# A change to a kernel

A Trainium2 kernel in raw Bass. Each change is traced through the code before it is run; then its result is given, and at the end why.

## The inputs

From the reference program:

~~~python
kernel_name = 'mk_decoder_preln_d2_seqx_r8_a7f19c'
~~~

The reference program's inputs, by name, type and shape:

~~~text
x: float32 [16, 128, 128]
ctx_1024: float32 [16, 77, 128]
mask_BxS2_bf1: bool [16, 77]
mask_BxS2_ik0: int32 [16, 77]
L0_attn_t_k: float32 [128, 128]
L0_attn_t_v: float32 [128, 128]
L0_attn_t_q: float32 [128, 128]
L0_attn_W1: float32 [32, 128]
L0_attn_b1: float32 [32]
L0_attn_W2: float32 [128, 32]
L0_attn_b2: float32 [128]
L0_xattn_Wq: float32 [128, 128]
L0_xattn_Wk: float32 [128, 128]
L0_xattn_Wv: float32 [128, 128]
L0_xattn_Wo: float32 [128, 128]
L0_xattn_bo: float32 [128]
L0_xattn_g1: float32 [128]
L0_xattn_b1: float32 [128]
L0_xattn_g2: float32 [128]
L0_xattn_b2: float32 [128]
L0_ffn_W_router: float32 [128, 8]
L0_ffn_b_router: float32 [8]
L0_ffn_W1: float32 [8, 128, 512]
L0_ffn_b1: float32 [8, 512]
L0_ffn_W2: float32 [8, 512, 128]
L0_ffn_b2: float32 [8, 128]
L1_attn_Wq: float32 [128, 128]
L1_attn_Wk: float32 [64, 128]
L1_attn_Wv: float32 [64, 128]
L1_attn_Wo: float32 [128, 128]
L1_attn_bo: float32 [128]
L1_xattn_Wq: float32 [128, 128]
L1_xattn_bq: float32 [128]
L1_xattn_Wk: float32 [128, 128]
L1_xattn_bk: float32 [128]
L1_xattn_Wv: float32 [128, 128]
L1_xattn_bv: float32 [128]
L1_ffn_gate_w: float32 [8, 128]
L1_ffn_w1: float32 [8, 512, 128]
L1_ffn_b1: float32 [8, 512]
L1_ffn_w2: float32 [8, 128, 512]
L1_ffn_b2: float32 [8, 128]
~~~

## The kernel

This version passes the check below. Parts that the changes do not touch are left out, as marked.

~~~python
import concourse.bass as bass
from concourse import mybir
from contextlib import ExitStack
F32 = mybir.dt.float32
F32R = mybir.dt.float32r
BF16 = mybir.dt.bfloat16
I32 = mybir.dt.int32
U32 = mybir.dt.uint32
U8 = mybir.dt.uint8
ALU = mybir.AluOpType
ACT = mybir.ActivationFunctionType
AX = mybir.AxisListType
NB = 16
P = 128
TC = 77
NH = 16
DH = P // NH
NG = 4
HG = NH // NG
# ... lines 20 to 23 left out
NE = 8
# ... lines 25 to 31 left out
GROUPS = (5, 5, 4, 2)
# ... lines 33 to 47 left out
SQUARES = ["ident", "tk", "tv", "tq",
           "x0_q", "x0_k", "x0_v", "x0_o", "s1_q", "s1_o", "x1_q", "x1_k", "x1_v"]
HALVES = ["s1_k", "s1_v"]
COLS = ["x0_g1", "x0_b1", "x0_g2", "x0_b2", "x1_bq", "x1_bk"]
ROWS = ["s1_o", "x1_v"]
def wait(eng, sem, value):
    if isinstance(value, int) and value <= 0:
        return
    eng.wait_ge(sem, value)
class Steps:
    def __init__(self, eng, sem, b, per):
        self.eng, self.sem, self.base, self.per, self.n = eng, sem, b * per, per, 0
    def done(self, ins):
        self.n += 1
        assert self.n <= self.per
        ins.then_inc(self.sem, 1)
        self.eng.wait_ge(self.sem, self.base + self.n)
    def end(self):
        assert self.n == self.per, (self.n, self.per)
def staggered(stages):
    rounds = [lag if isinstance(lag, dict) else dict(enumerate(lag if isinstance(lag, list) else [b + lag for b in range(NB)])) for lag, _ in stages]
    ends = [r for of in rounds for r in of.values()]
    for k in range(min(ends), max(ends) + 1):
        for of, (_, stage) in zip(rounds, stages):
            for b, r in of.items():
                if r == k:
                    stage(b, b % 2)
def scatter_rounds():
    rounds = []
    for b in range(NB):
        known = min(e for e in GROUP_END if e >= b) + 7
        rounds.append(max(known, rounds[-1] + 1 if rounds and known < NB + 4 else known))
# ... lines 80 to 91 stand in the diff
    return [([r + FIRST_SCATTER for r in SCATTER_ROUND] if name == "scat" else lag, stages[name]) for lag, name in table]
def later(stages):
    def shifted(lag):
        if isinstance(lag, list):
            return [r + NB + 1 for r in lag]
        return {of: r + NB + 1 for of, r in lag.items()} if isinstance(lag, dict) else lag + NB + 1
    return [(shifted(lag), stage) for lag, stage in stages]
FIRST_SCATTER = 2
def carve(whole):
    used = 0
    def tile(*shape):
        nonlocal used
        n = 1
        for d in shape:
            n *= d
        part = whole[:, used:used + n]
        used += n
        assert used <= whole.shape[1], used
        if len(shape) == 2:
            part = part.rearrange("p (a b) -> p a b", b=shape[1])
        elif len(shape) == 3:
            part = part.rearrange("p (a b c) -> p a b c", b=shape[1], c=shape[2])
        return part
    return tile
def build(nc, t, out):
    ctx = ExitStack()
    with ctx:
        def sb(name, shape, dt=F32):
            return ctx.enter_context(nc.sbuf_tensor(name, shape, dt))
        def sem(name):
            return ctx.enter_context(nc.semaphore(name))
        x = sb("x", [P, NB, P])
        sq = sb("sq", [P, len(SQUARES), P])
        half = sb("half", [P, len(HALVES), NH, DH])
# ... lines 126 to 131 left out
        alibi = sb("alibi", [P, NH, P], BF16)
# ... lines 133 to 138 left out
        for kv in context:
            own = carve(kv)
# ... lines 141 to 159 left out
        m["before"] = sb("before", [P, P], BF16)
# ... lines 161 to 166 left out
        m["scan_w2T"] = sb("scan_w2T", [P, P])
        m["scan_w2"] = sb("scan_w2", [P, HID])
        m["scan_b1c"] = sb("scan_b1c", [HID, 1])
        m["scan_b1r"] = sb("scan_b1r", [P, HID])
        m["mask_0"] = sb("mask_0", [P, NB, TC], BF16)
        m["mask_1"] = sb("mask_1", [P, NB, TC], BF16)
        m["countdown"] = sb("countdown", [P, NE])
        m["mk_0"] = sb("mk_0", [NB, TC], BF16)
        m["mk_1"] = sb("mk_1", [NB, 3, TC], BF16)
        room_v = sb("room_v", [P, 2 * NH * STRIP])
        m["v_s1"] = carve(room_v)(2, NH, STRIP)
        m["scan_work"] = scan_work(carve(room_v))
        m["scan_sems"] = {n: sem("t_" + n) for n in SCAN_SEMS}
        m["masks_made"] = sem("masks_made")
        m["c1"] = {n: sem("c1_" + n) for n in ("k", "v", "read", "spread")}
        loaded_scan = sem("loaded_scan")
        loaded_mask = sem("loaded_mask")
        masks_placed = sem("masks_placed")
        loaded_context = sem("loaded_context")
        loaded_rest = sem("loaded_rest")
        stored = sem("stored")
        m.update(masks_placed=masks_placed, loaded_scan=loaded_scan, loaded_mask=loaded_mask,
                 loaded_context=loaded_context, loaded_rest=loaded_rest, stored=stored)
        m["pack_loaded"] = sem("pack_loaded")
        m["blanked"] = [sem(f"blanked_{q}") for q in range(2)]
        m["scattered"] = [sem(f"scattered_{q}") for q in range(2)]
        m["table_ready"] = [sem(f"table_{q}") for q in range(2)]
        m["gap_ready"] = [sem(f"gap_{q}") for q in range(2)]
        m["y_loaded"] = [[sem(f"y_loaded_{q}_{g}") for g in range(len(RETURN[q]))] for q in range(2)]
# ... lines 196 to 202 stand in the diff
                m[n] = own(NB, P)
# ... lines 204 to 209 stand in the diff
            ("centre", (2, 1)), ("xn", (2, P)), ("xT", (P,)), ("qT", (2, P)), ("top", (NH,)), ("inv", (P,)), ("oT", (P,)))}
        own = carve(context[0])
        m["f_work"] = [own(*shape) for shape in ((NW, PACK), (NX, 1 + P), (2, FC, P), (NY, P))]
        m["xT_f"] = sb("xT_f", [P, 2, P])
        m["f_small"] = [sb(n, [P, NB]) for n in ("egap", "den")]
        m["to_row"] = sb("to_row", [P, NY, 1], U32)
        m["x_sems"] = {n: sem("x_" + n) for n in X_SEMS + ROUTE_SEMS}
        m["own_sems"] = {n: sem("s1_" + n) for n in X_SEMS + OWN_SEMS}
        m["f_sems"] = {n: sem("f_" + n) for n in EXPERT_SEMS}
        m["x_loaded"] = [sem(f"x_loaded{u}") for u in range(NX)]
        m["y_stored"] = [sem(f"y_stored{u}") for u in range(NY)]
        m["p_s"] = ctx.enter_context(nc.psum_tensor("p_s", [P, NG, 512], F32))
        m["p_pT"] = ctx.enter_context(nc.psum_tensor("p_pT", [P, 2, 512], F32))
        m["p_in"] = ctx.enter_context(nc.psum_tensor("p_in", [P, 512], F32))
        m["p_o"] = ctx.enter_context(nc.psum_tensor("p_o", [P, 512], F32))
        ts = scan(nc, m)
        x0 = attention(nc, m, "x0", TC, mask="mask_0", mask_rows=1, exp_scale=1.0, sel=1, q=0)
        s1 = attention(nc, m, "s1", P, mask=None, mask_rows=0, exp_scale=1.0 / SQRT_DH, sel=0)
        x1 = attention(nc, m, "x1", TC, mask="mask_1", mask_rows=3, exp_scale=1.0, sel=1, q=1)
        c1 = second_context(nc, m)
        f0 = experts(nc, m, 0, None)
        f1 = experts(nc, m, 1, out)
        with nc.Block() as block:
            @block.sync
            def _(sp):
                sp.wait_ge(m["masks_made"], MASK_STEPS)
                for g in range(NG):
                    r0 = STRIP * g
                    sp.dma_start(m["mask_0"][r0:r0 + 1, :, :].rearrange("a b k -> a (b k)"), m["mk_0"][:, :]).then_inc(m["masks_placed"], 16)
                    for r in range(3):
                        sp.dma_start(m["mask_1"][r0 + r:r0 + r + 1, :, :].rearrange("a b k -> a (b k)"),
                                     m["mk_1"][:, r, :]).then_inc(m["masks_placed"], 16)
                for q in range(2):
                    sp.dma_start(m["xs"][q].rearrange("(a r) d -> a (r d)", a=P), t["blank"].rearrange("(a r) d -> a (r d)", a=P)).then_inc(m["blanked"][q], 16)
                f0["sync"](sp)
                sp.wait_ge(m["f_sems"]["ws"], TILES)
                for e in range(NE):
                    sp.dma_start(m["pack"][:, e, :], t["pack_1"][e]).then_inc(m["pack_loaded"], 16)
                f1["sync"](sp)
            @block.gpsimd
            def _(pool):
                pool.wait_ge(m["loaded_rest"], 16 * m["n_rest"])
                nc.gpsimd.memset(m["x_work"]["prob"][:, :, NH * KM:], 0.0).then_inc(m["x_sems"]["set_up"], 1)
                nc.gpsimd.tensor_copy(m["send"][:, :, :, 0], m["token"][:, :, :]).then_inc(m["x_sems"]["set_up"], 1)
                pool.wait_ge(m["x_sems"]["set_up"], 2)
                staggered(rotation(FIRST_POOL, {**ts["gpsimd"](pool), **x0["gpsimd"](pool)}))
                pool.wait_ge(m["scan_sems"]["added"], NB)
                nc.gpsimd.memset(m["v_s1"][:, :, :, :], 0.0).then_inc(m["own_sems"]["set_up"], 1)
                f0["gpsimd"](pool)
                pool.wait_ge(m["c1"]["read"], 3 * (NB // 4))
                staggered(s1["gpsimd"](pool) + later(x1["gpsimd"](pool)))
                f1["gpsimd"](pool)
            @block.vector
            def _(dve):
# ... lines 264 to 271 stand in the diff
                f1["vector"](dve)
            @block.scalar
            def _(act):
                staggered(rotation(FIRST_ACT, {**ts["scalar"](act), **x0["scalar"](act), "c1": c1["scalar"](act)}))
                f0["scalar"](act)
                staggered(s1["scalar"](act) + later(x1["scalar"](act)))
                f1["scalar"](act)
            @block.tensor
# ... lines 280 to 288 stand in the diff
                f1["tensor"](pe)
def prelude(nc, t, m):
    x = m["x"]
    eye, ones = m["eye"], m["ones"]
    GS = 4
    ctx = ExitStack()
    with ctx:
        def sb(name, shape, dt=F32):
            return ctx.enter_context(nc.sbuf_tensor(name, shape, dt))
        def ps(name, c):
            return c.enter_context(nc.psum_tensor(name, [P, 512], F32))
        sems = []
        def sem(name):
            sems.append(nc.alloc_semaphore(name=name))
            return sems[-1]
        def flat(tile, g):
            return tile[:, GS * g:GS * (g + 1), :].rearrange("p b d -> p (b d)")
        w1T, w2T, w2, b1c, b1r = (m[k] for k in ("scan_w1T", "scan_w2T", "scan_w2", "scan_b1c", "scan_b1r"))
        z, zT, qT, e0T = (m[n] for n in ("z", "zT", "qT", "e0T"))
        tkv = sb("tkv", [P, P])
        stats = sb("stats", [P, GS, 6])
        mv = sb("mv", [P, NB, 2])
        var = sb("var", [P, NB])
        rstd = sb("rstd", [P, NB])
        set_pool, tkv_ready = sem("scan_set_pool"), sem("tkv_ready")
        loaded_x = [sem(f"loaded_x{g}") for g in range(NB // GS)]
        loaded_squares, loaded_c = sem("loaded_squares"), sem("loaded_c")
        v_zero = sem("v_zero")
        counted, centred, rstd_ready, normed = sem("s_counted"), sem("s_centred"), sem("s_rstd"), sem("s_normed")
        turned, xnT_sb = sem("s_turned"), sem("s_xnT_sb")
# ... lines 319 to 325 left out
        with ExitStack() as pctx:
            def csb(name, shape):
                return pctx.enter_context(nc.sbuf_tensor(name, shape, F32))
# ... lines 329 to 341 left out
            p_k, p_v, p_r = p_zT, [p_qT, p_e0T], [p_z, p_q[0]]
            GC = GS * TC
            def count(dve, src, st, mv_, s_counted, s_centred, g):
# ... lines 345 to 362 left out
            with nc.Block() as block:
                @block.sync
                def _(sp):
# ... lines 366 to 387 left out
                    lr = m["loaded_rest"]
                    rest = [(m["ctx_k"][1][:, :, :], t["ctxT"]), (m["bo_x0"][:, :], t["top_rows"][:, 0:P]),
                            (m["bo_s1"][:, :], t["rows"][ROWS.index("s1_o"):ROWS.index("s1_o") + 1, :].to_broadcast([P, P]))]
                    rest.append((m["bo_x1"][:, :], t["rows"][ROWS.index("x1_v"):ROWS.index("x1_v") + 1, :].to_broadcast([P, P])))
# ... lines 392 to 407 left out
                    m["n_rest"] = len(rest)
# ... lines 409 to 411 left out
                def _(pool):
# ... lines 413 to 419 left out
                    set_up = m["scan_sems"]["set_up"]
# ... lines 421 to 431 left out
                def _(dve):
# ... lines 433 to 438 left out
                    for g in groups:
                        dve.wait_ge(loaded_x[g], 16)
                        count(dve, *of_x, g)
# ... lines 442 to 448 left out
                    for g in groups:
                        count(dve, *of_c, g)
# ... lines 451 to 457 left out
                    for g in groups:
                        dve.wait_ge(v_ready, g + 1)
                        keep_values(nc, m, 0, g, p_v[g % 2], p_r[g % 2], v_kept)
# ... lines 461 to 463 left out
                def _(act):
                    def copy(s, done, to, bank, g):
                        act.wait_ge(s, g + 1)
                        nc.scalar.activation(to, bank, ACT.Copy).then_inc(done, 1)
                    def copy_x(g):
                        copy(turned, xnT_sb, flat(xnT, g), p_x[g % 2][:, :], g)
                    def copy_cT(g):
                        act.wait_ge(c_turned, g + 1)
                        nc.scalar.activation(flat(cnT, g), p_x[g % 2][:, 0:GC], ACT.Identity,
                                             bias=m["col"]("x0_b2"), scale=m["col"]("x0_g2")).then_inc(cT_sb, 1)
# ... lines 474 to 482 left out
                    def spread_cT(g):
                        act.wait_ge(cT_sb, g + 1)
                        wait(act, v_ready, g - 1)
                        for to, keys in spread(firsts[:, g % 2], lasts[:, g % 2], cnT, g):
                            nc.scalar.activation(to, keys, ACT.Copy).then_inc(c_spread, 1)
                    copy_cT(0)
                    spread_cT(0)
                    for g in groups:
# ... lines 491 to 493 left out
                        copy(k_ready, k_sb, flat(m["ctx_k"][0], g), p_k[:, 0:GC], g)
                @block.tensor
                def _(pe):
# ... lines 497 to 525 left out
                        mm(p_e0T[:, :], tkv[:, :], flat(xnT, g), start=True, stop=True).then_inc(e0T_ready, 1)
                        pe.wait_ge(zT_sb, g + 1)
                        wait(pe, z_sb, g)
                        for j in range(GS):
                            last = nc.tensor.transpose(p_z[:, P * j:P * (j + 1)], zT[:, GS * g + j, :], eye)
                        last.then_inc(z_ready, 1)
                        pe.wait_ge(qT_sb, g + 1)
                        wait(pe, q_added, g - 1)
                        for j in range(GS):
                            last = nc.tensor.transpose(p_q[g % 2][:, P * j:P * (j + 1)], qT[:, GS * g + j, :], eye)
                        last.then_inc(q_ready, 1)
                    pe.wait_ge(m["loaded_context"], 16 * CONTEXT_LOADS)
                    turn_c(0)
                    for g in groups:
                        if g + 1 < len(groups):
                            turn_c(g + 1)
                        pe.wait_ge(cT_sb, g + 1)
                        if g == 0:
                            pe.wait_ge(zT_sb, len(groups))
                            pe.wait_ge(qT_sb, len(groups))
                            pe.wait_ge(z_sb, len(groups))
                        elif g == 1:
                            pe.wait_ge(e0T_sb, len(groups))
                            pe.wait_ge(q_added, len(groups))
                        wait(pe, k_sb, g)
                        mm(p_k[:, 0:GC], m["w"]("x0_k"), flat(cnT, g), start=True, stop=True).then_inc(k_ready, 1)
                        wait(pe, v_kept, 2 * (g - 1))
                        pe.wait_ge(c_spread, 2 * (g + 1))
                        values(p_v[g % 2], p_r[g % 2], mm, firsts[:, g % 2], lasts[:, g % 2], m["w"]("x0_v")).then_inc(v_ready, 1)
        nc.clear_and_free_semaphores(sems)
# ... lines 556 to 590 stand in the diff
    return dict(tensor=tensor, vector=vector, scalar=scalar)
def spread(first, last, keysT, g):
    GS = 4
    keys = keysT[:, GS * g:GS * (g + 1), :]
    for to, at, n in ((first, 0, KM), (last, TC - KR, KR)):
        yield (to.rearrange("p b (r k) -> p b r k", k=n), keys[:, :, at:at + n].unsqueeze(2).to_broadcast([P, GS, P // n, n]))
def values(p_v, p_r, mm, first, last, wv):
    for j in range(4):
        of = slice(P * j, P * (j + 1))
        mm(p_v[:, of], first[:, j, :], wv, start=True, stop=True)
        ins = mm(p_r[:, of], last[:, j, :], wv, start=True, stop=True)
    return ins
def keep_values(nc, m, q, g, p_v, p_r, done):
    GS = 4
    strips = m["ctx_v"][q][:, GS * g:GS * (g + 1), :].rearrange("k b (n r d) -> k (b n) r d", r=4, d=2 * DH)
    nc.vector.tensor_tensor(strips[:, :, 0:4:3, :], p_v[:, :].rearrange("k (n r d) -> k n r d", r=2, d=2 * DH),
                            m["keep_v"][:, :].unsqueeze(1).unsqueeze(1).to_broadcast([P, GS * NG, 2, 2 * DH]),
                            ALU.mult).then_inc(done, 1)
    nc.vector.tensor_tensor(m["ctx_vr"][q][:, GS * g:GS * (g + 1), :].rearrange("k b (n d) -> k (b n) d", d=8 * DH),
                            p_r[:, :].rearrange("k (n d) -> k n d", d=8 * DH),
                            m["keep_vr"][:, :].unsqueeze(1).to_broadcast([P, 2 * GS, 8 * DH]), ALU.mult).then_inc(done, 1)
SCAN_SEMS = ("set_up", "acts", "a", "a_sb", "sq", "th", "hT", "h", "slope", "num", "eT", "eT_sb", "e", "e_sb", "dh", "da", "g1", "g2", "g1b", "g2b",
             "b1_new", "w2T_new", "w1_new", "w2_new", "aq", "hqT", "out", "added", "zero", "safe", "den", "strips_scored")
def scan_work(own):
    return {n: own(*shape[1:])[0:shape[0]] for n, shape in (
        ("hT", [P, P]), ("hqT", [P, P]), ("h", [P, HID + 1]), ("a", [P, HID]), ("a2", [P, HID]), ("th", [P, HID]), ("zero", [P, HID]),
        ("safe", [P, HID]), ("den", [P, HID]), ("num", [P, 2, HID]), ("slope", [P, HID]), ("eT", [P, P]), ("e", [P, P]), ("da", [P, HID]))}
def scan(nc, m):
    x, eye, ones = m["x"], m["eye"], m["ones"]
    z, zT, qT, e0T = (m[n] for n in ("z", "zT", "qT", "e0T"))
    w1T, w2T, w2, b1c, b1r = (m[k] for k in ("scan_w1T", "scan_w2T", "scan_w2", "scan_b1c", "scan_b1r"))
    hT, hqT, h, a, a2, th, zero, safe, den, num, slope, eT, e, da = (
        m["scan_work"][n] for n in ("hT", "hqT", "h", "a", "a2", "th", "zero", "safe", "den", "num", "slope", "eT", "e", "da"))
    chain, side = m["p_s"][:, 3, :], m["p_pT"][:, 1, :]
# ... lines 625 to 628 left out
    s = m["scan_sems"]
    (set_up, acts_ready, a_ready, a_sb, sq_ready, th_ready, hT_ready, h_ready, slope_done, num_done, eT_ready, eT_sb, e_ready, e_sb, dh_ready,
     da_ready, g1_ready, g2_ready, g1b_ready, g2b_ready, b1_new, w2T_new, w1_new, w2_new, aq_ready, hqT_ready, out_ready, added, a_zero, a_safe, den_done) = (
        s[n] for n in SCAN_SEMS[:-1])
    q_sb, lg_sb, res_done = (m["x_sems"][n] for n in ("q_sb", "lg_sb", "res_done"))
# ... lines 634 to 648 left out
    def vector(dve):
        def w2n(b, p):
# ... lines 651 to 654 left out
        def eTa(b, p):
            dve.wait_ge(eT_ready, b + 1)
            wait(dve, e_ready, b)
            nc.vector.tensor_tensor(eT, p_eT, e0T[:, b, :], ALU.add).then_inc(eT_sb, 1)
        def slope2(b, p):
            dve.wait_ge(den_done, 2 * (b + 1))
            nc.vector.reciprocal(den, den).then_inc(slope_done, 1)
        def slope3(b, p):
# ... lines 663 to 670 left out
        def to_da(b, p):
# ... lines 672 to 674 left out
            nc.vector.tensor_tensor(da, p_dh, slope, ALU.mult).then_inc(da_ready, 1)
        def w1n(b, p):
            dve.wait_ge(g1_ready, b + 1)
            wait(dve, aq_ready, b)
            nc.vector.scalar_tensor_tensor(w1T[:, :], g_w1T, -GRAD, w1T[:, :], ALU.mult, ALU.add).then_inc(w1_new, 1)
        def b1n(b, p):
            dve.wait_ge(g1b_ready, b + 1)
            wait(dve, hqT_ready, b)
            for w_, g_ in ((b1r[0:1, :], g_b1r), (b1c[:, :], g_b1c)):
                nc.vector.scalar_tensor_tensor(w_, g_, -GRAD, w_, ALU.mult, ALU.add).then_inc(b1_new, 1)
        def w2Tn(b, p):
# ... lines 686 to 688 left out
            nc.vector.scalar_tensor_tensor(w2T[0:HID + 1, :], g_w2T, -GRAD, w2T[0:HID + 1, :], ALU.mult, ALU.add).then_inc(w2T_new, 1)
# ... lines 690 to 692 left out
        return dict(w2n=w2n, eTa=eTa, slope2=slope2, slope3=slope3, da=to_da, w1n=w1n, b1n=b1n, w2Tn=w2Tn, comb=add_out)
    def scalar(act):
        def to_hT(b, p):
# ... lines 696 to 700 left out
            wait(act, b1_new, 2 * b)
            nc.scalar.activation(hT[0:HID, :], p_aT, ACT.Gelu, bias=b1c[:, 0:1]).then_inc(hT_ready, 1)
        def copy_a(b, p):
# ... lines 704 to 706 left out
            nc.scalar.activation(a2, p_a, ACT.Square, scale=0.5).then_inc(sq_ready, 1)
# ... lines 708 to 713 left out
        def to_hqT(b, p):
            act.wait_ge(aq_ready, b + 1)
            act.wait_ge(b1_new, 2 * (b + 1))
# ... lines 717 to 723 left out
    def tensor(pe):
        mm = nc.tensor.matmul
        def to_aT(b, p):
# ... lines 727 to 729 left out
            wait(pe, w1_new, b)
            mm(p_aT, w1T[:, :], zT[:, b, :], start=True, stop=True).then_inc(acts_ready, 1)
        def to_a(b, p):
            wait(pe, w1_new, b)
            wait(pe, w2T_new, b)
            wait(pe, b1_new, 2 * b)
# ... lines 736 to 742 left out
        def to_eT(b, p):
            pe.wait_ge(hT_ready, b + 1)
            wait(pe, w2T_new, b)
            mm(p_eT, w2T[:, :], hT, start=True, stop=True).then_inc(eT_ready, 1)
        def to_dh(b, p):
            pe.wait_ge(eT_sb, b + 1)
            wait(pe, w2_new, b)
            mm(p_dh, eT, w2[:, :], start=True, stop=True).then_inc(dh_ready, 1)
        def turn_e(b, p):
            pe.wait_ge(eT_sb, b + 1)
            pe.wait_ge(sq_ready, b + 1)
            wait(pe, w2_new, b)
            nc.tensor.transpose(p_e, eT, eye).then_inc(e_ready, 1)
        def grad_w1(b, p):
            pe.wait_ge(da_ready, b + 1)
            mm(g_w1T, z[:, b, :], da, start=True, stop=True).then_inc(g1_ready, 1)
        def grad_b1(b, p):
            pe.wait_ge(da_ready, b + 1)
            pe.wait_ge(e_sb, b + 1)
            mm(g_b1c, da, ones[:, 0:1], start=True, stop=True)
            mm(g_b1r, ones[:, 0:1], da, start=True, stop=True).then_inc(g1b_ready, 1)
# ... lines 764 to 767 left out
        def to_aqT(b, p):
            pe.wait_ge(w1_new, b + 1)
# ... lines 770 to 772 left out
        def to_out(b, p):
            pe.wait_ge(hqT_ready, b + 1)
            pe.wait_ge(w2T_new, b + 1)
            wait(pe, res_done, b - 3)
            mm(p_out, hqT, w2T[:, :], start=True, stop=True).then_inc(out_ready, 1)
        return dict(aT=to_aT, a=to_a, gw2=grad_w2, eT=to_eT, dh=to_dh, e_=turn_e, g1=grad_w1, g1b=grad_b1, g2=grad_w2T, aq=to_aqT, out=to_out)
    return dict(gpsimd=gpsimd, vector=vector, scalar=scalar, tensor=tensor)
X_SEMS = ("set_up", "biased", "counted", "in_pool", "normed", "turned", "turned_sb", "projected", "inv_ready", "q_sb", "k_sb", "v_sb",
          "scored", "top_done", "shifted", "exped", "p_turned", "pT_sb", "mixed", "o_done", "projected_o", "res_done")
# ... lines 782 to 786 left out
X_CHUNKS = NH // 2 + NH // 8
def x_work(sb):
    w = {}
    for n, shape in (("stats", [2, 6]), ("mv", [2, 2]), ("var", [2, 1]), ("rstd", [2, 1]), ("centre", [2, 1]), ("xn", [2, P]), ("xT", [P]), ("qT", [2, P]),
                     ("kT", [2, HG, TC]), ("top", [NH]), ("prob", [2, X_CHUNKS * P]), ("pT", [X_CHUNKS, P]), ("inv", [P]), ("oT", [P]),
# ... lines 792 to 798 left out
    w["count"], w["filled"], w["tiles"] = sb("x_count", [NE, 1]), sb("x_filled", [NE, NB]), sb("x_tiles", [NE, 1])
# ... lines 800 to 802 left out
def attention(nc, m, name, T, mask, mask_rows, exp_scale, sel, q=None):
# ... lines 804 to 809 left out
    chunks = NH if own else X_CHUNKS
    sets = [range(c, min(c + 4, chunks)) for c in range(0, chunks, 4)]
    NS = len(sets)
    of_strip = [[HG * g + i for i in range(HG)] if own else [2 * g, 2 * g + 1, NH // 2 + g // 2] for g in range(NG)]
    parts = [(0, T, 0, T)] if own else [(0, KM, 0, KM), (NH * KM, KR, KM, TC)]
# ... lines 815 to 817 left out
    beside = m["scan_sems"] if name == "x0" else None
    PIECES = 2 if beside else 1
    IN_POOL, IN_POOL_0 = (2, 0) if beside else (1, 2 * NB) if q else (3, 0)
    SHIFTED_0, TOP_0 = (2 * 2 * NB, 2 * NB) if name == "x1" else (0, 0)
    SHIFTS = NPARTS * PIECES
    if own:
        w = dict(m["own_work"])
        prob, v, kT, pT = m["prob_s1"], m["v_s1"], w["kT"], w["pT"]
        v_flat, k_flat = w["v_flat"][0:T], w["k_flat"]
    else:
        w = m["x_work"]
        prob, kT, pT = w["prob"], w["kT"], w["pT"]
    stats, mv, var, rstd, centre, xn, xT, qT, top, inv, oT = (w[n] for n in ("stats", "mv", "var", "rstd", "centre", "xn", "xT", "qT", "top", "inv", "oT"))
    def prob_of(p, part):
        at_, width, k0, k1 = part
        return prob[:, p, at_:at_ + NH * width].rearrange("p (h k) -> p h k", k=width)[:, :, width - (k1 - k0):]
    p_s, p_pT, p_in, p_o = m["p_s"], m["p_pT"], m["p_in"], m["p_o"]
    if beside:
        hqT_ready, added, strips_scored = beside["hqT"], beside["added"], beside["strips_scored"]
        heads = [(0, 12, 6, p_s[:, 0:2, 0:6 * T].rearrange("p g (h k) -> p g h k", k=T)),
                 (12, 16, 4, p_s[:, 2:3, 0:4 * T].rearrange("p g (h k) -> p g h k", k=T))]
        banks = ((range(0, 6), 0), (range(6, 12), 2), (range(12, 16), 3))
        strips = [[(0, 4, 0, 0)], [(0, 2, 0, 4), (2, 4, 1, 0)], [(0, 4, 1, 2)], [(0, 4, 2, 0)]]
    else:
        heads = [(0, NH, HG, p_s[:, :, 0:GW].rearrange("p g (h k) -> p g h k", k=T))]
# ... lines 843 to 847 left out
    sems = m["own_sems"] if own else m["x_sems"]
    set_up, biased, counted, in_pool, normed, turned, turned_sb, projected, inv_ready, q_sb, k_sb, v_sb = (sems[n] for n in X_SEMS[0:12])
    scored, top_done, shifted, exped, p_turned, pT_sb, mixed, o_done, projected_o, res_done = (sems[n] for n in X_SEMS[12:])
    if own:
        v_flat_sb, k_flat_sb, combined = (sems[n] for n in OWN_SEMS)
    else:
# ... lines 854 to 856 left out
        count, filled, tiles, passed, skips, expert, skipped = (w[n] for n in ("count", "filled", "tiles", "passed", "skips", "expert", "skipped"))
        table, send = m["table"], m["send"]
        p_rx, p_lg, p_r = p_in[:, P:2 * P], p_in[:, 2 * P:2 * P + NE], p_o[:, 3 * P:3 * P + NE * max(GROUPS)]
        p_c = p_pT[:, 0, :]
# ... lines 861 to 877 left out
    def gpsimd(pool):
        def rstd_of(b, p):
# ... lines 880 to 886 left out
            if beside:
# ... lines 888 to 930 left out
        def route_rstd(b, p):
# ... lines 932 to 937 left out
            if beside:
# ... lines 939 to 954 left out
        if beside:
# ... lines 956 to 959 left out
    def vector(dve):
# ... lines 961 to 966 left out
        def count_x(b, p):
# ... lines 968 to 972 left out
            if beside:
# ... lines 974 to 985 left out
        def shift(b, p):
# ... lines 987 to 990 left out
            for part in parts:
                k0, k1 = part[2:]
                for h0, h1, per, bank in heads:
                    nc.vector.tensor_tensor(prob_of(p, part)[:, h0:h1, :].rearrange("p (g h) k -> p g h k", h=per), bank[:, :, :, k0:k1],
                                            top[:, h0:h1].rearrange("p (g h) -> p g h", h=per).unsqueeze(3).to_broadcast([P, (h1 - h0) // per, per, k1 - k0]),
                                            ALU.subtract).then_inc(shifted, 1)
# ... lines 997 to 1003 left out
        def residual(b, p):
            dve.wait_ge(projected_o, FIRST + b + 1)
            if not beside:
# ... lines 1007 to 1015 left out
        def choose(b, p):
# ... lines 1017 to 1042 left out
        def address(b, p):
# ... lines 1044 to 1049 left out
            nc.vector.tensor_tensor(row[:, of, :], p_r[:, 0:NE * n].rearrange("p (b e) -> p b e", e=NE),
# ... lines 1051 to 1056 left out
        if beside:
            return dict(count=count_x, scale=scale_out, max=find_top, shift=shift, res=residual, rcount=route_count, choose=choose, address=address)
        if own:
            return [(-1, count_x), (-2, combine), (4, scale_out), (AHEAD, find_top), (4, residual), (AHEAD, shift)]
        return [(LAG + 1, choose), (-1, count_x), (3, scale_out), (1, find_top), (3, residual),
                (LAG + 1, address), (1, shift), (3, route_count)]
    def make_table(dve):
        k = Steps(dve, table_step, q, 6)
        dve.wait_ge(counts_ready, q + 1)
        k.done(nc.vector.tensor_copy(count[:, :], p_c[0:NE, 0:1]))
        k.done(nc.vector.tensor_scalar(filled[:, :], m["fills"][:, :], count[:, 0:1], None, ALU.is_lt))
# ... lines 1068 to 1078 left out
    def scalar(act):
        def normalise(b, p):
# ... lines 1081 to 1083 left out
            nc.scalar.activation(xn[:, p, :], x[:, b, :], ACT.Identity, bias=centre[:, p, :], scale=rstd_in(b)).then_inc(normed, 1)
        def turn_in(b, p):
            n = FIRST + b
            act.wait_ge(turned, n + 1)
            if q is not None and not beside:
                wait(act, r_turned, FIRST + b - LAG + 1)
            wait(act, projected, n)
            if name == "x0":
                nc.scalar.activation(xT, pi_x, ACT.Identity, bias=m["col"]("x0_b1"), scale=m["col"]("x0_g1")).then_inc(turned_sb, 1)
            else:
                nc.scalar.activation(xT, pi_x, ACT.Copy).then_inc(turned_sb, 1)
        def copy_k(b, p):
            act.wait_ge(projected, b + 1)
            wait(act, k_sb, b - 1)
            nc.scalar.activation(k_flat[:, p, :], pi_k[:, 0:T], ACT.Copy).then_inc(k_flat_sb, 1)
        def copy_v(b, p):
            act.wait_ge(projected, b + 1)
            wait(act, v_sb, b - 1)
            nc.scalar.activation(v_flat[:, p, :], pi_v, ACT.Copy).then_inc(v_flat_sb, 1)
        def copy_q(b, p):
            n = FIRST + b
            act.wait_ge(projected, n + 1)
            if q is not None and not beside:
                wait(act, routed, FIRST + b - LAG + 1)
            wait(act, scored, n - 1)
            if name == "x1":
                nc.scalar.activation(qT[:, p, :], pi_q, ACT.Identity, bias=m["col"]("x1_bq")).then_inc(q_sb, 1)
            else:
                nc.scalar.activation(qT[:, p, :], pi_q, ACT.Copy).then_inc(q_sb, 1)
        def exps(b, p):
            for part_no, part in enumerate(parts):
                act.wait_ge(shifted, SHIFTED_0 + SHIFTS * b + PIECES * (part_no + 1))
                to = prob_of(p, part)
                nc.scalar.activation(to, to, ACT.Exp, scale=exp_scale).then_inc(exped, 1)
        def copy_pT(groups):
            def run(b, p):
# ... lines 1120 to 1125 stand in the diff
            return run
        def route_norm(b, p):
            act.wait_ge(r_in_pool, IN_POOL_0 + IN_POOL * (b + 1))
            nc.scalar.activation(send[:, b, :, 1:], x[:, b, :].unsqueeze(1).to_broadcast([P, 2, P]), ACT.Identity,
                                 bias=r_centre[:, b:b + 1], scale=rstd_out(b)).then_inc(r_normed, 1)
        def route_turn(b, p):
            act.wait_ge(r_turned, FIRST + b + 1)
            if not beside:
                act.wait_ge(turned, FIRST + min(b + LAG + 1, NB))
            wait(act, routed, FIRST + b - 1)
            nc.scalar.activation(xr[:, p, :], p_rx, ACT.Copy).then_inc(xr_sb, 1)
        def logits(b, p):
            act.wait_ge(routed, FIRST + b + 1)
            if not beside:
                act.wait_ge(projected, FIRST + min(b + LAG + 1, NB))
            nc.scalar.activation(lg[:, b, :], p_lg, ACT.Copy).then_inc(lg_sb, 1)
        if beside:
            return dict(c_turn=turn_in, c_q=copy_q, exp=exps, pT0=copy_pT((0,)), pT1=copy_pT((1,)), pT2=copy_pT((2,)), c_rturn=route_turn, c_rlg=logits)
        if own:
            return [(1, copy_k), (1, copy_q), (1, copy_v), (3, copy_pT((0, 1))), (0, turn_in), (3, copy_pT((2, 3))),
                    (2, exps), (-1, normalise)]
        return [(0, turn_in), (LAG, route_turn), (2, copy_pT((0, 1))), (2, copy_pT((2,))), (-1, normalise),
                (LAG, logits), (0, copy_q), (LAG - 1, route_norm), (1, exps)]
    def tensor(pe):
        mm = nc.tensor.matmul
        def bank_read(b):
            wait(pe, q_sb, FIRST + min(b, NB))
            if own:
                wait(pe, k_flat_sb, b)
                wait(pe, v_flat_sb, b)
            else:
                wait(pe, lg_sb, FIRST + b - LAG)
            if after_s1 and b == 0:
                for n in ("q_sb", "k_flat_sb", "v_flat_sb"):
                    pe.wait_ge(after_s1[n], NB)
        def turn_in(b, p):
            pe.wait_ge(normed, FIRST + b + 1)
            if beside:
                pe.wait_ge(hqT_ready, min(b + 2, NB))
                if b + 1 == NB:
                    pe.wait_ge(lg_sb, b - LAG)
            else:
                bank_read(b)
            nc.tensor.transpose(pi_x, xn[:, p, :], eye).then_inc(turned, 1)
        def project(b, p):
            pe.wait_ge(turned_sb, FIRST + b + 1)
            if q is not None:
                wait(pe, xr_sb, FIRST + b - LAG + (0 if beside else 1))
            last = mm(pi_q, m["w"](name + "_q"), xT, start=True, stop=True)
            if own:
                wk, wv = (m["half"][:, j, :, :].rearrange("p h d -> p (h d)") for j in range(2))
                mm(pi_k[:, 0:T], wk, xT, start=True, stop=True)
                last = mm(pi_v, xT, wv, start=True, stop=True)
            last.then_inc(projected, 1)
        def alibis(b, p):
            for bank, (hs, strip) in enumerate(banks):
                mm(p_s[:, bank, 0:len(hs) * T], m["ident_bf"][:, :], m["alibi"][:, hs[0]:hs[-1] + 1, :].rearrange("p h k -> p (h k)"), start=True, stop=False)
        def score(b, p):
            wait(pe, shifted, SHIFTED_0 + SHIFTS * b)
            if after_s1 and b == 0:
# ... lines 1186 to 1191 stand in the diff
                    r = slice(STRIP * strip, STRIP * strip + mask_rows)
                    mm(to.rearrange("p (h k) -> p h k", k=T), ones_bf[r, :],
                       m[mask][r, b, :].unsqueeze(1).to_broadcast([mask_rows, len(hs), T]), start=True, stop=False)
                elif b:
                    mm(to, m["ident_bf"][:, :], m["alibi"][:, hs[0]:hs[-1] + 1, :].rearrange("p h k -> p (h k)"), start=True, stop=False)
            pe.wait_ge(q_sb, FIRST + b + 1)
            pe.wait_ge(k_sb, FIRST + b + 1)
            for g in (0, 2, 3, 1) if beside else range(NG):
                r = slice(STRIP * g, STRIP * (g + 1))
                if beside and g == 1:
                    pe.wait_ge(strips_scored, 2 * (b + 1))
                for i0, i1, bank, at in strips[g]:
                    last = mm(p_s[:, bank, at * T:(at + i1 - i0) * T], qT[r, p, :], kT[r, p, i0:i1, :].rearrange("p h k -> p (h k)"),
                              start=False, stop=g in (1, 3) if beside else True)
                if beside and g in (0, 2):
                    last.then_inc(strips_scored, 1)
            last.then_inc(scored, 1)
        def turn_p(groups):
            def run(b, p):
                for g in groups:
                    pe.wait_ge(exped, NPARTS * (FIRST + b + 1))
                    wait(pe, pT_sb, NS * (FIRST + b) + (g if beside else max(g - 1, 0)))
                    if after_s1 and b == 0 and g == 0:
                        pe.wait_ge(after_s1["pT_sb"], NH // 4 * NB)
                    for c in sets[g]:
                        last = nc.tensor.transpose(p_pT[:, 0 if beside else g % 2, P * (c % 4):P * (c % 4 + 1)], prob[:, p, P * c:P * (c + 1)], eye)
                    last.then_inc(p_turned, 1)
            return run
        def values(b, p, i, g):
            c, r = of_strip[g][i], slice(STRIP * g, STRIP * (g + 1))
            if own:
                return v[:, p, c, :]
            if i < 2:
                return m["ctx_v"][q][:, b, STRIP * c:STRIP * (c + 1)]
            return m["ctx_vr"][q][:, b, r]
        def mix(b, p):
            wait(pe, res_done, FIRST + b)
            if beside:
# ... lines 1230 to 1237 left out
            for i in range(len(of_strip[0])):
                for g in range(NG):
                    c, r = of_strip[g][i], slice(STRIP * g, STRIP * (g + 1))
                    mm(po_mix[r, :], values(b, p, i, g), pT[:, c, :], start=i == 0, stop=i == len(of_strip[0]) - 1)
            for i in range(len(of_strip[0])):
                for g in range(NG):
                    c, r = of_strip[g][i], slice(STRIP * g, STRIP * (g + 1))
                    rows_of = m["ones_s1"][:, i, :] if own else m["ones_x"][:, i if i < 2 else 2 + g % 2, :]
                    last = mm(po_sum[r, :], rows_of, pT[:, c, :], start=i == 0, stop=i == len(of_strip[0]) - 1)
            last.then_inc(mixed, 1)
        def project_o(b, p):
# ... lines 1249 to 1251 left out
            elif beside:
# ... lines 1253 to 1256 left out
        def route_turn(b, p):
            pe.wait_ge(r_normed, FIRST + b + 1)
            if beside:
# ... lines 1260 to 1262 left out
        def logits(b, p):
            pe.wait_ge(xr_sb, FIRST + b + 1)
            if beside:
# ... lines 1266 to 1269 left out
        def rank(b, p):
# ... lines 1271 to 1276 left out
            pe.wait_ge(res_done, FIRST + min(b + LAG - (1 if beside else 2), NB))
            if beside:
                pe.wait_ge(added, min(b + 8, NB))
            to = p_r[:, 0:NE * n].rearrange("p (b e) -> p b e", e=NE)
            last = mm(to, m["before"][:, :], chosen[:, of, :], start=True, stop=n == 1 and g == 0)
            if g:
                pe.wait_ge(summed, FIRST_GROUP + g)
                last = mm(to, ones_bf[:, :], sofar[:, g - 1, :].unsqueeze(1).to_broadcast([P, n, NE]), start=False, stop=n == 1)
            for a in range(of.start, b):
                k = b - a
                last = mm(to[:, n - k:n, :], ones_bf[:, :], chosen[:, a, :].unsqueeze(1).to_broadcast([P, k, NE]),
                          start=False, stop=a == b - 1)
            last.then_inc(ranked, 1)
        if beside:
            return dict(score=score, turn_in=turn_in, project=project, tp0=turn_p((0,)), tp1=turn_p((1,)), tp2=turn_p((2,)), mix=mix, po=project_o,
                        rturn=route_turn, rlogit=logits, rank=rank)
        if own:
            return [({0: -1}, alibis), (AHEAD, score), (3, turn_p((0, 1))), (4, project_o), (0, turn_in), (3, turn_p((2, 3))), (0, project), (3, mix)]
        return [(1, score), (0, turn_in), (LAG, route_turn), (2, turn_p((0, 1))), (LAG + 1, rank), (3, project_o),
                (2, turn_p((2,))), (LAG, logits), (0, project), (2, mix)]
    def count_tokens(pe):
        mm = nc.tensor.matmul
# ... lines 1299 to 1303 left out
    return dict(gpsimd=gpsimd, vector=vector, scalar=scalar, tensor=tensor, table=make_table, count=count_tokens)
# ... lines 1305 to 1319 left out
def experts(nc, m, q, out):
# ... lines 1321 to 1328 left out
    p_x = [m["p_pT"][:, u, :] for u in range(2)]
    p_h = [[m["p_s"][:, 2 * u + v, :] for v in range(2)] for u in range(2)]
# ... lines 1331 to 1397 left out
    def scalar(act):
# ... lines 1399 to 1424 left out
        if out is not None:
            act.wait_ge(wts_ready, 3 * (q + 1))
            for g, of in enumerate(pieces):
                act.wait_ge(y_loaded[g], 16 * 2)
                for b in of:
                    nc.scalar.activation(back[:, b, 0, :], back[:, b, 0, :], ACT.Copy, scale=wts[:, 0, b:b + 1]).then_inc(weighed, 1)
    def tensor(pe):
        mm = nc.tensor.matmul
# ... lines 1433 to 1486 left out
def kernel(**inputs):
# ... lines 1488 to 1494 left out
    squares = {"ident": np.eye(P, dtype=np.float32),
# ... lines 1496 to 1498 left out
               "x1_q": T(a["L1_xattn_Wq"]), "x1_k": T(a["L1_xattn_Wk"]), "x1_v": T(a["L1_xattn_Wv"])}
# ... lines 1500 to 1507 left out
    slopes = 2.0 ** -(np.arange(NH) + 1.0)
# ... lines 1509 to 1556 left out
~~~

## The check

Each version is built for the chip and then run in the instruction-level simulator with its race detector on. The run must end, and the outputs must be finite and agree with the reference within bounds. A version can fail by a data race, a semaphore race, a deadlock, NaN or inf, wrong values, a read of memory that it has not written, or a refusal by the build. The simulator fills memory that was never written with NaN and refuses most reads of bytes that still belong to an earlier tile.

## Change 1, to the kernel above

~~~diff
--- before.py
+++ after.py
@@ -80,12 +80,12 @@
     return rounds
 SCATTER_ROUND = scatter_rounds()
 FIRST_PE = ((3, "score"), (0, "aT"), (1, "aq"), (0, "a"), (4, "tp0"), (5, "po"), (0, "eT"), (2, "turn_in"), (1, "gw2"), (4, "tp1"), (1,
-    "out"), (0, "e_"), (0, "dh"), (4, "tp2"), ({0: 21, 1: 23}, "c1"), (8, "rank"), (2, "project"), (0, "g2"), (0, "g1"), (7, "rturn"), (4, "mix"), (0, "g1b"), (7,
+    "out"), (0, "e_"), (0, "dh"), (4, "tp2"), (8, "rank"), (2, "project"), (0, "g2"), ({0: 0, 1: 1, 2: 2, 3: 2}, "c1"), (0, "g1"), (7, "rturn"), (4, "mix"), (0, "g1b"), (7,
     "rlogit"))
 FIRST_DVE = ((5, "scale"), (8, "choose"), (3, "max"), (0, "eTa"), (5, "res"), (1, "w2n"), (0, "slope2"), (0, "slope3"), (1, "comb"), (0,
-    "da"), (8, "address"), (3, "shift"), (1, "count"), (0, "w1n"), (5, "rcount"), (0, "b1n"), (0, "w2Tn"), ({0: 21}, "c1"))
+    "da"), (8, "address"), (3, "shift"), (1, "count"), (0, "w1n"), (5, "rcount"), (0, "b1n"), (0, "w2Tn"), ({0: 0, 1: 1, 2: 2, 3: 2}, "c1"))
 FIRST_ACT = ((0, "hT"), (1, "hq"), (0, "acopy"), (4, "pT0"), (2, "c_turn"), (0, "h"), (4, "pT1"), (0, "e"), (4, "pT2"), (2, "c_q"), (7,
-    "c_rturn"), (3, "exp"), (7, "c_rlg"), ({0: 18, 1: 19, 2: 20, 3: 20}, "c1"))
+    "c_rturn"), (3, "exp"), (7, "c_rlg"), ({0: -1, 1: 0, 2: 1, 3: 1}, "c1"))
 FIRST_POOL = ((2, "rstd"), (2, "norm"), (0, "slope0"), (0, "slope1"), (7, "rnorm"), (9, "scat"), (2, "kT"), (6, "rrstd"))
 def rotation(table, stages):
     assert len(table) == len(stages), (sorted(stages), table)
@@ -196,7 +196,6 @@
         back, own_scores = sb("back", [P, NB * 2 * P]), sb("own_scores", [P, 2 * NH * P])
         m["back"] = carve(back)(NB, 2, P)
         m["prob_s1"] = carve(own_scores)(2, NH * P)
-        m["spread"] = [part(NB // 4, 4, P) for part in (carve(own_scores), carve(own_scores[:, NH * P:]))]
         for room, names in ((back, ("z", "zT")), (own_scores, ("qT", "e0T"))):
             own = carve(room)
             for n in names:
@@ -204,6 +203,8 @@
         prelude(nc, t, m)
         m["send"] = sb("send", [P, NB, 2, 1 + P])
         m["x_work"] = x_work(sb)
+        m["spread"] = [m["x_work"]["pT"][:, 0:8, :].rearrange("p (n b) q -> p n b q", n=2),
+                       m["x_work"]["prob"][:, 0, 0:8 * P].rearrange("p (n b q) -> p n b q", n=2, b=4)]
         own = carve(context[0])
         m["own_work"] = {n: own(*shape) for n, shape in (
             ("pT", (NH, P)), ("kT", (2, HG, P)), ("v_flat", (2, P)), ("k_flat", (2, P)), ("stats", (2, 6)), ("mv", (2, 2)), ("var", (2, 1)), ("rstd", (2, 1)),
@@ -264,8 +265,6 @@
                 dve.wait_ge(m["loaded_rest"], 16 * m["n_rest"])
                 staggered(rotation(FIRST_DVE, {**ts["vector"](dve), **x0["vector"](dve), "c1": c1["vector"](dve)}))
                 x0["table"](dve)
-                for g in range(1, NB // 4):
-                    c1["vector"](dve)(g, g % 2)
                 f0["vector"](dve)
                 staggered(s1["vector"](dve) + later(x1["vector"](dve)))
                 x1["table"](dve)
@@ -280,9 +279,6 @@
             def _(pe):
                 staggered(rotation(FIRST_PE, {**ts["tensor"](pe), **x0["tensor"](pe), "c1": c1["tensor"](pe)}))
                 x0["count"](pe)
-                for g in range(2, NB // 4):
-                    c1["tensor"](pe)(g, g % 2)
-                pe.wait_ge(m["c1"]["read"], 3 * (NB // 4))
                 f0["tensor"](pe)
                 staggered(s1["tensor"](pe) + later(x1["tensor"](pe)))
                 x1["count"](pe)
@@ -556,35 +552,30 @@
         nc.all_engine_barrier()
 def second_context(nc, m):
     GS, s = 4, m["c1"]
-    p_v, p_r, p_k = [m["p_s"][:, 2 * u, :] for u in range(2)], [m["p_s"][:, 2 * u + 1, :] for u in range(2)], m["p_pT"][:, 1, :]
+    p_v, p_r, p_k = (m["p_s"][:, n, :] for n in range(3))
     keysT = m["ctx_k"][1]
     def flat(g):
         return keysT[:, GS * g:GS * (g + 1), :].rearrange("p b k -> p (b k)")
     def tensor(pe):
         mm = nc.tensor.matmul
         def products(g, u):
-            if g == 0:
-                pe.wait_ge(m["x_sems"]["shifted"], 4 * NB)
-                for n, count in (("w1_new", NB), ("b1_new", 2 * NB), ("w2T_new", NB)):
-                    pe.wait_ge(m["scan_sems"][n], count)
-            wait(pe, s["read"], 3 * (g - 1))
+            wait(pe, s["read"], 3 * g)
             pe.wait_ge(s["spread"], 2 * (g + 1))
-            values(p_v[u], p_r[u], mm, m["spread"][0][:, g], m["spread"][1][:, g], m["w"]("x1_v")).then_inc(s["v"], 1)
-            wait(pe, s["read"], 3 * g)
+            values(p_v, p_r, mm, m["spread"][u][:, 0], m["spread"][u][:, 1], m["w"]("x1_v")).then_inc(s["v"], 1)
             mm(p_k[:, 0:GS * TC], m["w"]("x1_k"), flat(g), start=True, stop=True).then_inc(s["k"], 1)
         return products
     def scalar(act):
         def copies(g, u):
             if g == 0:
-                act.wait_ge(m["scan_sems"]["aq"], NB)
-                act.wait_ge(m["scan_sems"]["eT_sb"], NB)
-            for to, keys in spread(m["spread"][0][:, g], m["spread"][1][:, g], keysT, g):
+                act.wait_ge(m["loaded_rest"], 16 * m["n_rest"])
+            wait(act, s["v"], g - 1)
+            for to, keys in spread(m["spread"][u][:, 0], m["spread"][u][:, 1], keysT, g):
                 nc.scalar.activation(to, keys, ACT.Copy).then_inc(s["spread"], 1)
         return copies
     def vector(dve):
         def keep(g, u):
             dve.wait_ge(s["v"], g + 1)
-            keep_values(nc, m, 1, g, p_v[u], p_r[u], s["read"])
+            keep_values(nc, m, 1, g, p_v, p_r, s["read"])
             dve.wait_ge(s["k"], g + 1)
             nc.vector.tensor_scalar(flat(g), p_k[:, 0:GS * TC], m["col"]("x1_bk"), None, ALU.add).then_inc(s["read"], 1)
         return keep
@@ -1120,6 +1111,8 @@
                 for g in groups:
                     act.wait_ge(p_turned, NS * (FIRST + b) + g + 1)
                     wait(act, mixed, FIRST + b)
+                    if beside and b == 0:
+                        act.wait_ge(m["c1"]["v"], NB // 4)
                     of = slice(sets[g][0], sets[g][-1] + 1)
                     nc.scalar.activation(pT[:, of, :].rearrange("k c q -> k (c q)"), p_pT[:, 0 if beside else g % 2, 0:P * len(sets[g])],
                                          ACT.Copy).then_inc(pT_sb, 1)
@@ -1186,6 +1179,7 @@
                 pe.wait_ge(after_s1["shifted"], NB)
             if FIRST + b == 0 and mask:
                 pe.wait_ge(m["masks_placed"], 64 * NG)
+                pe.wait_ge(m["c1"]["read"], 3 * (NB // 4))
             for bank, (hs, strip) in enumerate(banks):
                 to = p_s[:, bank, 0:len(hs) * T]
                 if mask:
~~~

### Trace

1. The hunks in order.
   - Stage tables: "c1" moves from PE rounds 21 and 23, DVE round 21 and ACT rounds 18 to 20 to PE and DVE `{0: 0, 1: 1, 2: 2, 3: 2}` and ACT `{0: -1, 1: 0, 2: 1, 3: 1}`. On PE it now stands between "g2" and "g1". On DVE it stays last, as it does on ACT.
   - `build`: the two `m["spread"]` areas leave `own_scores` and become views of `x_work["pT"]` chunks 0 to 7 and of `prob[:, 0, 0:1024]`.
   - DVE and PE blocks: the trailing c1 loops and the PE wait on `read` go.
   - `second_context`: `p_v, p_r, p_k` become banks 0, 1 and 2 of `p_s`. The start waits go. `read` is awaited at `3 * g`, and ACT awaits `v` at `g - 1`.
   - `copy_pT`: a wait on `c1["v"]` at 4 for x0, b = 0.
   - `score`: a wait on `c1["read"]` at 12 when `FIRST + b == 0 and mask`.

2. Sizes of the new views. `X_CHUNKS = NH // 2 + NH // 8` is 10. Eight chunks of 128 are 1024 elements, so both views split into 2 x 4 x 128 and `m["spread"][u][:, 0]` is `[P, 4, P]`, which is what `spread` and `values` take. Pool's set-up memset writes `prob[:, :, NH * KM:]`. KM is on a line left out; `of_strip` puts the first 8 of the 10 chunks on the first part, which gives NH * KM = 1024, so the memset does not touch the view. The shapes hold.

3. Can ACT overwrite a spread area that PE still reads? With u = g % 2, areas are shared by g = 0 and 2, and by g = 1 and 3. `wait(act, s["v"], g - 1)` gives v >= 1 for g = 2 and v >= 2 for g = 3. The increment sits on the last matmul of `values(...)`, and TensorE completes matmuls in program order as the Trainium skill states in its TensorE page. That closes the reuse.

4. Can x0 overwrite the areas early? The first x0 write of `pT` is `copy_pT` at b = 0, behind `act.wait_ge(m["c1"]["v"], NB // 4)`. The first x0 write of `prob[:, 0]` below 1024 is `shift` at b = 0 on DVE. The `scored` increment for b = 0 follows PE's `pe.wait_ge(m["c1"]["read"], 3 * (NB // 4))`, and all 12 reads follow the fourth `v`. The opening lines of `shift` are left out, but DVE itself has to finish the last `keep` before the round 3 shift, and that `keep` waits `v` at 4. Closed by either route.

5. Banks. The scan works in `p_s[:, 3, :]` and `p_pT[:, 1, :]`; c1 now works in banks 0 to 2 of `p_s`. PE writes them for g only after `wait(pe, s["read"], 3 * g)`. `keep_values` increments `read` twice and the `tensor_scalar` once, so 3 * g means that every read of trip g - 1 is complete. The x0 scores into banks 0 to 2 start behind `read` at 12. No bank is shared while in use.

6. In-place keys. ACT reads `keysT` for g, PE waits `spread` at 2 * (g + 1) before it reads `flat(g)`, and DVE writes `flat(g)` only after `dve.wait_ge(s["k"], g + 1)`. The load is covered by `act.wait_ge(m["loaded_rest"], 16 * m["n_rest"])` at g = 0. Ordered.

7. The single `read` wait is now stricter than before: the deleted code let `values` run with `3 * (g - 1)`. Whether the queues can advance therefore needs the stage order. `staggered` walks rounds k, then the table's entries in order, then the b of each entry whose round is k. `rotation` only maps the table's names onto stages in that order.

8. Round -1 and round 0. ACT issues c1(0) in round -1, so `spread` reaches 2. PE in round 0: aT(0), a(0), eT(0), e_(0), dh(0), g2(0), c1(0), g1(0), g1b(0). c1(0) needs `spread` >= 2 and no `read`, so it goes through, and g1(0) follows. DVE in round 0 runs eTa(0), slopes, da(0), w1n(0), b1n(0), w2Tn(0), then c1(0), after which `read` is 3. ACT ends round 0 with c1(1), `spread` 4.

9. Round 1. PE's c1(1) stands after g2(1) and before g1(1). It needs `read` >= 3 from DVE's end of round 0 and `spread` >= 4 from ACT's end of round 0. Neither depends on PE's g1(1). It passes, giving v = 2 and k = 2. DVE passes w1n(1) after g1(1) and ends the round with c1(1), `read` 6. ACT's c1(2) needs v >= 1 and c1(3) needs v >= 2; both are met, and `spread` reaches 8.

10. Round 2 puts two trips in one entry: `2: 2, 3: 2`. PE issues, after g2(2), c1(2) and then c1(3), and only then g1(2). c1(2) needs `read` >= 6 and `spread` >= 6, both met; v and k become 3. c1(3) begins with `wait(pe, s["read"], 3 * g)`, which is `read` >= 9.

11. Who brings `read` from 6 to 9? Only `keep(2, 0)` on DVE, since each keep adds 3. DVE's round 2 order is fixed by FIRST_DVE: ..., "da", ..., "count", "w1n", "b1n", "w2Tn", and last "c1". So w1n(2) comes before keep(2). Its first line is `dve.wait_ge(g1_ready, b + 1)`, `g1_ready` >= 3.

12. Who brings `g1_ready` to 3? `grad_w1` with b = 2: `mm(g_w1T, z[:, b, :], da, ...).then_inc(g1_ready, 1)`, the "g1" stage with lag 0, hence round 2 on PE. It stands after c1(3) in PE's stream. PE stands at `read` >= 9 and cannot reach it.

13. Could anything break the cycle? PE at c1(3) waits for DVE's keep(2), DVE at w1n(2) waits for PE's g1(2), and g1(2) is behind c1(3). A wait blocks its engine's instruction stream, so neither side can get past. No other stage increments `read` or `g1_ready`. Rounds 0 and 1 escaped only because they hold one trip each, whose `read` count came from an earlier DVE round. The left-out lines of w2n, count and the other stages can add waits but cannot remove these.

14. Other possible first failures. Up to this point no unwritten byte is read in the spread areas: `spread` is written by ACT in full before each `values`, and `pT` has no earlier x0 use. The removed waits on `w1_new`, `b1_new`, `w2T_new`, `aq` and `eT_sb` guarded `p_pT` bank 1, the scan's bank 3 and the `qT`/`e0T` storage, none of which c1 touches any more. SBUF growth is none, because the spread views lie in existing tiles.

15. Weighing. The storage and bank moves close. The cycle of steps 10 to 13 is fixed by program order and holds on every schedule: PE at `read` >= 9, DVE at `g1_ready` >= 3, in round 2, before any score is made. The forecast is a deadlock.

Verdict before the run: it deadlocks (chance of passing: 2 in 100).

### Result

The version deadlocked.

~~~text
DeadlockException: Deadlock detected!
simulate(): machine quiescent with 6 timeline(s) still parked — deadlock:
  Core 0: DVE waits for PE, PE waits for DVE.
  Core 0: DVE is stuck at I-3755 (EventSemaphore, just before kernel.py:670): t_g1 (Sem116) is 2 and must be >= 3. PE I-10118 (Matmult, kernel.py:749) would add 1, but comes 10 instructions after I-10107, where PE is stuck; 13 more instructions would add to it.
  Core 0: PE is stuck at I-10107 (EventSemaphore, just before kernel.py:591): c1_read (Sem135) is 6 and must be >= 9. DVE I-3766 (TensorTensor, kernel.py:597) would add 1, but comes 7 instructions after I-3755, where DVE is stuck; 5 more instructions would add to it.
  Core 0: SP is stuck at I-619 (EventSemaphore, just before kernel.py:1462): table_0 (Sem148) is 0 and must be >= 1. DVE I-4772 (TensorTensor, kernel.py:1066) would add 1, but comes 584 instructions after I-3755, where DVE is stuck; 1 more instruction would add to it.
  Core 0: ACT is stuck at I-6611 (EventSemaphore, just before kernel.py:693): t_acts (Sem101) is 3 and must be >= 4. PE I-10137 (Matmult, kernel.py:722) would add 1, but comes 24 instructions after I-10107, where PE is stuck; 12 more instructions would add to it.
  Core 0: PL is stuck at I-1943 (TensorScalarPtr, kernel.py:628): t_a_sb (Sem103) is 3 and must be >= 4. ACT I-6619 (Activation, kernel.py:697) would add 1, but comes 5 instructions after I-6611, where ACT is stuck; 12 more instructions would add to it.
~~~

## Trying a fix

Steps 10 to 13 found this fault: PE is stuck at c1_read 6 of 9 and DVE at t_g1 2 of 3. The slot of "c1" ahead of "g1" in FIRST_PE is at fault; "c1" has to follow "g1b" yet finish before the round 3 score.

~~~diff
--- before.py
+++ after.py
@@ -81,6 +81,6 @@
 SCATTER_ROUND = scatter_rounds()
 FIRST_PE = ((3, "score"), (0, "aT"), (1, "aq"), (0, "a"), (4, "tp0"), (5, "po"), (0, "eT"), (2, "turn_in"), (1, "gw2"), (4, "tp1"), (1,
-    "out"), (0, "e_"), (0, "dh"), (4, "tp2"), (8, "rank"), (2, "project"), (0, "g2"), ({0: 0, 1: 1, 2: 2, 3: 2}, "c1"), (0, "g1"), (7, "rturn"), (4, "mix"), (0, "g1b"), (7,
-    "rlogit"))
+    "out"), (0, "e_"), (0, "dh"), (4, "tp2"), (8, "rank"), (2, "project"), (0, "g2"), (0, "g1"), (7, "rturn"), (4, "mix"), (0, "g1b"), (7,
+    "rlogit"), ({0: 0, 1: 1, 2: 2, 3: 2}, "c1"))
 FIRST_DVE = ((5, "scale"), (8, "choose"), (3, "max"), (0, "eTa"), (5, "res"), (1, "w2n"), (0, "slope2"), (0, "slope3"), (1, "comb"), (0,
     "da"), (8, "address"), (3, "shift"), (1, "count"), (0, "w1n"), (5, "rcount"), (0, "b1n"), (0, "w2Tn"), ({0: 0, 1: 1, 2: 2, 3: 2}, "c1"))
~~~

With "c1" last, PE has issued g1(2) and g1b(2) before it waits for `read` at 9, so DVE can pass w1n, b1n and w2Tn and run keep(2). Then c1(3) and keep(3) bring `read` to 12 before score(0) in round 3. ACT's c1(3) still finds v at 2 after PE's round 1. The remaining risk is a hidden race over the early stores into the second context or the spread views, whose allocation lines are partly left out. Chance of passing: 85 in 100.

The patched version passed the check.

The run confirms that the reordered table passes the check, on the simulator and not on a chip. The patch cures the cycle and keeps every trip in its round; it gives up the slot of trips 0 to 3 between "g2" and "g1" on PE. "has to follow "g1b"" is too strong: moving the DVE entry "c1" ahead of "w1n" would likely also do, though it rests on left-out waits and was not run. The try's claim that DVE passes `w2Tn` also rests on left-out lines, the opening waits of `w2Tn` and the body of "g2"; the pass settles it.

## Why change 1 failed

A wait blocks its engine's stream, so a trip's release must not stand behind work that the waiting engine issues later; this comes from the code and the message. Before the change, "c1" ran in PE rounds 21 and 23 and DVE round 21, with the remaining trips after the rotation, when no `w1n` was left to wait for a "g1".

A chip would hang too, since the Trainium skill's hang page lists unsatisfiable semaphore waits as a cause (not run).

The trace in hindsight. The forecast was right, by the right cause; steps 10 to 12 decided it.

Step 13 is false in one phrase: rounds 0 and 1 each hold a trip "whose `read` count came from an earlier DVE round". Trip 0 asks 3 * 0 = 0, and `wait` returns without a wait, as step 8 had said; only trip 1 took its 3 from an earlier DVE round. Step 4's "all 12 reads follow the fourth `v`" is false as worded: the first nine precede it, because trip 3 starts only at `read` >= 9. Its conclusion stands, since a count of 12 needs trip 3's `keep`, which waits for `v` at 4.

Step 7's "`rotation` only maps the table's names onto stages" is false as worded: the printed return also replaces the lag of "scat" by the rounds of `SCATTER_ROUND`, each plus `FIRST_SCATTER`. That entry is Pool's, and the order of the entries stays, so the cycle is not affected.

Step 13 also relied on left-out lines being unable to remove the cycle, and step 4 on the unprinted opening of `shift`, with a second route. The result settles that rounds 0 and 1 pass; the patched version's pass supports the storage and bank closures.

To carry over. When two trips share one buffer in statically ordered engine streams, check that the consumer's release of the first does not stand behind a stage that waits for work the producer issues after its own wait for that release.
